# A change to a kernel

A Trainium2 kernel in Tile for eight cores. Each change is traced through the code before it is run; then its result is given, and at the end why.

## The inputs

From the reference program:

~~~python
kernel_name = 'mk_prb_d1_jaxref_r8_3ebd5c'
~~~

The reference program's inputs, by name, type and shape, before any split over the cores:

~~~text
L0_attn_hidden_states: bfloat16 [16, 512, 128]
L0_attn_Wq: bfloat16 [128, 128]
L0_attn_bq: bfloat16 [128]
L0_attn_Wk: bfloat16 [128, 128]
L0_attn_bk: bfloat16 [128]
L0_attn_Wv: bfloat16 [128, 128]
L0_attn_bv: bfloat16 [128]
L0_attn_Wo: bfloat16 [128, 128]
L0_attn_bo: bfloat16 [128]
L0_attn_rel_k: bfloat16 [41, 8]
L0_attn_rel_v: bfloat16 [41, 8]
L0_ffn_g1: bfloat16 [128]
L0_ffn_g2: bfloat16 [128]
L0_ffn_Wq: bfloat16 [128, 128]
L0_ffn_Wkc: bfloat16 [32, 128]
L0_ffn_Wvc: bfloat16 [32, 128]
L0_ffn_Wo: bfloat16 [128, 128]
L0_ffn_Wr: bfloat16 [8, 128]
L0_ffn_expert_bias: bfloat16 [8]
L0_ffn_sW1: bfloat16 [128, 128]
L0_ffn_sW2: bfloat16 [128, 128]
L0_ffn_sW3: bfloat16 [128, 128]
L0_ffn_eW1: bfloat16 [8, 128, 128]
L0_ffn_eW2: bfloat16 [8, 128, 128]
L0_ffn_eW3: bfloat16 [8, 128, 128]
~~~

## The kernel

This version passes the check below. Parts that the changes do not touch are left out, as marked.

~~~python
import numpy as np
import ml_dtypes
import concourse.tile as tile
import concourse.bass as bass
from concourse import mybir
F32 = mybir.dt.float32
F32R = mybir.dt.float32r
BF = mybir.dt.bfloat16
AF = mybir.ActivationFunctionType
OP = mybir.AluOpType
AX = mybir.AxisListType
BIG = 1e30
def input_shard_spec():
    return {"L0_attn_hidden_states": (("core_a", "core_b", "hbm"), None, None)}
def _consts():
    c = {}
    c["ident"] = np.eye(128)
    sel = np.zeros((128, 16, 32)); mr0 = np.zeros((128, 16, 32))
    for o in range(128):
        sel[o, o // 8, o % 8] = 1
        mr0[o, o // 8, 8:24] = 1
    c["sel"] = sel.reshape(128, 512); c["mr0"] = mr0.reshape(128, 512)
# ... lines 23 to 49 left out
    c["mbd"] = mbd.reshape(128, 32); c["seli"] = seli.reshape(128, 128)
    return c
def kernel(tc, ins, outs):
    nc = tc.nc
    V, A, G, T = nc.vector, nc.scalar, nc.gpsimd, nc.tensor
    def full(t):
        return t[tuple(slice(None) for _ in t.shape)]
    A_ = lambda n: full(ins["L0_attn_" + n])
    F_ = lambda n: full(ins["L0_ffn_" + n])
# ... lines 59 to 67 left out
    from contextlib import ExitStack
    RT32 = float(np.sqrt(32.0))
    with ExitStack() as es:
        P1 = es.enter_context(tc.sbuf_pool(name="p1", bufs=1))
        PA = es.enter_context(tc.sbuf_pool(name="pa", bufs=2))
        DP = es.enter_context(tc.tile_pool(name="dp", bufs=1, space=bass.MemoryType.DRAM))
        cur, kept = {}, {}
        def once(pool, shape, dt, name, **k):
            if name not in kept:
                kept[name] = pool.tile(shape, dt, name=name, **k)
            return kept[name]
        def ring(shape, dt=F32, name="S"):
            return cur["ps"].tile(shape, dt, name=name, tag="S", bufs=cur["nS"])
        def misc(shape, dt=F32, name="M"):
            return cur["ps"].tile(shape, dt, name=name, tag="M", bufs=cur["nM"])
        def avb(shape, name):
            return cur["ps"].tile(shape, F32, name=name, tag="AV", bufs=1)
        def mm(out, lhsT, rhs, start, stop=True, **k):
            T.matmul(out, lhsT=lhsT, rhs=rhs, start=start, stop=stop, skip_group_check=True, **k)
        cur.update(ps=es.enter_context(tc.psum_pool(name="ps", bufs=1)), nS=2, nM=3)
        def natural(t, b):
            return t[:, 512 * b:512 * b + 512].rearrange("d (p t) -> d t p", t=4)
        X = P1.tile([128, 8, 128], BF, name="X")
        for b in range(2):
            (nc.scalar if b else nc.sync).dma_start(out=X[:, 4 * b:4 * b + 4, :], in_=x[b].rearrange("(p q) e -> p q e", q=4))
        CF = P1.tile([128, 640], F32, name="CF")
        CB = P1.tile([128, w], BF, name="CB")
        C = {n: CB[:, offs[n][0]:offs[n][0] + offs[n][1]] for n in names}
        ID, IDF, MQ = C["ident"], CF[:, 0:128], CF[:, 128:640]
        def load(ap, shape, name, eng=nc.sync):
            t = P1.tile(shape, BF, name=name)
            eng.dma_start(out=t[:], in_=ap)
            return t
        nc.scalar.dma_start(out=CF[:], in_=cf_d[:, :])
        nc.scalar.dma_start(out=CB[:], in_=cb_d[:, :])
        fWq = load(F_("Wq"), [128, 128], "fWq")
        fWkc = load(F_("Wkc"), [32, 128], "fWkc")
        g12 = P1.tile([128, 2], BF, name="g12")
# ... lines 106 to 111 left out
        cols = P1.tile([128, 4], BF, name="cols")
# ... lines 113 to 120 left out
        bvb = P1.tile([128, 128], BF, name="bvb")
        nc.sync.dma_start(out=bvb[:], in_=A_("bv").partition_broadcast(128))
        rvb = P1.tile([128, 2, 8], BF, name="rvb")
        nc.sync.dma_start(out=rvb[:], in_=bass.AP(rvt, 0, [[0, 128], [320, 2], [1, 8]]))
        aWo = load(A_("Wo"), [128, 128], "aWo")
        bob = P1.tile([128, 128], BF, name="bob")
# ... lines 127 to 129 left out
        ebb = P1.tile([128, 8], BF, name="ebb")
        nc.sync.dma_start(out=ebb[:], in_=F_("expert_bias").partition_broadcast(128))
        Wn = {}
        for n in ("1", "3", "2"):
            t = P1.tile([128, 9, 128], BF, name="Wn" + n)
# ... lines 135 to 137 left out
        Qs = P1.tile([97, 4, 1024], BF, name="Qs", tag="u2")
        Ks = P1.tile([97, 1024], BF, name="Ks")
        wsrc = P1.tile([128, 512], BF, name="wsrc")
        V.memset(wsrc[:], 0.0)
        nc.gpsimd.dma_start(out=Ks[96:97, :], in_=rows_d[:, 0:1024])
        nc.gpsimd.dma_start(out=Qs[96:97, :, :].rearrange("p a b -> p (a b)"), in_=rows_d[:, 1024:5120])
        def warm(n, rhs):
            pj = ring([128, 512])
            for _ in range(n):
                mm(pj[:], wsrc[:, 0:128], rhs, True)
        warm(28, wsrc[:])
        neg = P1.tile([128, 16], F32, name="neg")
        G.memset(neg[:], -0.5)
        wup = P1.tile([128, 1], F32, name="wup")
        A.activation(out=wup[:], in_=neg[:, 0:1], func=AF.Exp)
        zf = P1.tile([128, 128], F32, name="zf")
        G.memset(zf[:], 0.0)
        G.memset(zf[:, 64:96], 1.0)
        VF = P1.tile([128, 2, 8, 128], F32R, name="VF", tag="u1")
        V.tensor_copy(out=VF[:, 0], in_=zf[:].unsqueeze(1).to_broadcast([128, 8, 128]))
        for s in range(4):
            V.tensor_copy(out=VF[:, 1, :, 32 * s:32 * s + 32],
                          in_=(zf[:, 64:96] if s == 3 else zf[:, 0:32]).unsqueeze(1).to_broadcast([128, 8, 32]))
        rkrep = P1.tile([41, 4, 32], BF, name="rkrep")
        TB = P1.tile([128, 4, 70], BF, name="TB")
        rwt = [P1.tile([128, 4, 4, 101], BF, name=f"rw{i}") for i in range(2)]
        NRS = 3
        rst = [P1.tile([128, 16 * 288 + 96], BF, name=f"rs{i}") for i in range(NRS)]
        st = P1.tile([128, 8, 6], F32, name="st")
        mv = P1.tile([128, 8, 2], F32, name="mv")
        vv = P1.tile([128, 2, 2, 4], F32, name="vv")
        nmr = P1.tile([128, 8], F32, name="nmr")
        xnb = P1.tile([128, 8, 128], BF, name="xnb", tag="xnb")
        nx = P1.tile([128, 8, 128], F32, name="nx")
        g12f = P1.tile([128, 2], F32, name="g12f")
        V.tensor_copy(out=g12f[:, 0:1], in_=g12[:, 0:1])
        nh = P1.tile([128, 1024], BF, name="nh")
        nl = P1.tile([128, 1024], BF, name="nl")
        xnT = P1.tile([128, 1024], BF, name="xnT")
        for b in range(2):
# ... lines 178 to 188 left out
            for t in range(4):
                V.tensor_scalar(out=nx[:, 4 * b + t, :], in0=X[:, 4 * b + t, :], scalar1=mv[:, 4 * b + t, 0:1],
                                scalar2=vv[:, b, 1, t:t + 1], op0=OP.subtract, op1=OP.mult)
                T.transpose(ptr[:, t, :], nx[:, 4 * b + t, :], IDF)
            A.activation(out=natural(nh, b), in_=ptr[:], func=AF.Identity, scale=g12f[:, 0:1])
            V.scalar_tensor_tensor(out=natural(nl, b), in0=ptr[:], scalar=g12f[:, 0:1], in1=natural(nh, b), op0=OP.mult, op1=OP.subtract)
        ptw = misc([128, 8, 128], BF)
        T.transpose(ptw[:, 0, :], fWq[:], ID)
        T.transpose(ptw[:, 1, 0:32], fWkc[:], ID[0:32, 0:32])
        T.transpose(ptw[:, 2, 0:32], fWvc[:], ID[0:32, 0:32])
        WqTr = P1.tile([128, 4, 3, 32], BF, name="WqTr")
        WkTr = P1.tile([128, 3, 32], BF, name="WkTr")
        WvfT = P1.tile([128, 32], BF, name="WvfT")
# ... lines 202 to 204 left out
        def fproj(b, h):
            cl = slice(512 * b, 512 * b + 512)
            wt = WkTr[:] if h < 0 else WqTr[:, h]
            dst = Ks[:, cl] if h < 0 else Qs[:, h, cl]
            lo = 32 if h < 0 else 64
            pq = misc([96, 512])
            mm(pq[:], wt.rearrange("p a b -> p (a b)"), nh[:, cl], True, False)
            mm(pq[:], wt.rearrange("p a b -> p (a b)"), nl[:, cl], False)
            A.copy(out=dst[0:96], in_=pq[:])
            V.tensor_tensor(out=dst[lo:lo + 32], in0=pq[lo:lo + 32], in1=dst[lo:lo + 32], op=OP.subtract)
        def fvals(b):
            pv = misc([128, 4, 32])
            for t in range(4):
                cl = slice(512 * b + t * 128, 512 * b + t * 128 + 128)
                mm(pv[:, t, :], nh[:, cl], WvfT[:], t == 0, False)
                mm(pv[:, t, :], nl[:, cl], WvfT[:], False)
            V.tensor_copy(out=VF[:, 0, 4 * b:4 * b + 4, 0:32], in_=pv[:])
            V.tensor_copy(out=VF[:, 1, 4 * b:4 * b + 4, 32:64], in_=pv[:])
# ... lines 223 to 225 left out
        WT = {n: P1.tile([128, 9, 128], BF, name="WT" + n) for n in ("1", "3", "2")}
        WofT = P1.tile([128, 128], F32, name="WofT")
        WrT = P1.tile([128, 8], BF, name="WrT")
        WvT = P1.tile([128, 128], BF, name="WvT")
        WoT = P1.tile([128, 128], BF, name="WoT")
        SELQ = P1.tile([128, 512], BF, name="SELQ")
        D = P1.tile([128, 1], F32, name="D")
        bqk = P1.tile([128, 8], F32, name="bqk")
        WqTx = P1.tile([128, 512], BF, name="WqTx")
        WkTx = P1.tile([128, 512], BF, name="WkTx")
        Qn = P1.tile([128, 2, 4, 512], BF, name="Qn")
        Kn = P1.tile([128, 2, 4, 512], BF, name="Kn")
        MT = P1.tile([128, 128 * 8], BF, name="MT")
        MR = P1.tile([128, 160], BF, name="MR")
        ML = P1.tile([128, 160], BF, name="ML")
        Va = P1.tile([128, 16, 17, 16], BF, name="Va")
        BV = P1.tile([128, 2, 16, 8], F32, name="BV")
        xn = nx
        RS = {}
        def late_memsets():
            with tc.issue_after(pw0.ins):
                late_memsets_()
# ... lines 248 to 262 left out
        def xnt(b):
            ptb = misc([128, 4, 128], BF)
            for t in range(4 * b, 4 * b + 4):
                A.activation(out=xnb[:, t, :], in_=X[:, t, :], func=AF.Identity, scale=vv[:, b, 0, t % 4:t % 4 + 1], bias=nmr[:, t:t + 1])
                T.transpose(ptb[:, t % 4, :], xnb[:, t, :], ID)
            A.copy(out=natural(xnT, b), in_=ptb[:])
        def selw():
            cf = P1.tile([128, 2], F32, name="cf_")
            V.tensor_copy(out=cf[:], in_=cols[:, 2:4])
            V.tensor_tensor(out=D[:], in0=cf[:, 0:1], in1=cf[:, 1:2], op=OP.subtract)
            V.scalar_tensor_tensor(out=SELQ[:], in0=C["mr0"], scalar=D[:], in1=C["sel"], op0=OP.mult, op1=OP.add)
            pwk = misc([128, 512])
            mm(pwk[:], aWk[:], C["sel"], True)
            A.copy(out=WkTx[:], in_=pwk[:])
            pwq = misc([128, 512])
            mm(pwq[:], aWq[:], SELQ[:], True)
            A.copy(out=WqTx[:], in_=pwq[:])
        def selb():
            pb = misc([128, 16])
            for hg in range(4):
                mm(pb[:, hg:hg + 1], SELQ[:, hg * 128:hg * 128 + 128], cols[:, 0:1], hg == 0)
            for hg in range(4):
                mm(pb[:, 4 + hg:5 + hg], C["sel"][:, hg * 128:hg * 128 + 128], cols[:, 1:2], False, False)
                mm(pb[:, 4 + hg:5 + hg], C["sel"][:, hg * 128:hg * 128 + 128], cols[:, 3:4], False)
            V.tensor_copy(out=bqk[:], in_=pb[:, 0:8])
        def qk(b, hg, k):
            pq = misc([128, 512])
            mm(pq[:], (WkTx if k else WqTx)[:, hg * 128:hg * 128 + 128], xnT[:, b * 512:b * 512 + 512], True)
            if k:
                V.scalar_tensor_tensor(out=Kn[:, b, hg, :], in0=pq[:], scalar=bqk[:, 4 + hg:5 + hg], in1=C["ind"], op0=OP.add, op1=OP.add)
            else:
                V.scalar_tensor_tensor(out=Qn[:, b, hg, :], in0=pq[:], scalar=bqk[:, hg:hg + 1], in1=MQ, op0=OP.add, op1=OP.mult)
        def reltabs():
            V.tensor_copy(out=rkrep[:, :, 0:8], in_=rk41[:].unsqueeze(1).to_broadcast([41, 4, 8]))
            pt_ = misc([128, 70])
            mm(pt_[:], rkrep[:].rearrange("p a b -> p (a b)"), C["ohk"][0:41, :], True)
            for g in range(4):
                V.tensor_copy(out=TB[32 * g:32 * g + 32, g, :], in_=pt_[32 * g:32 * g + 32, :])
# ... lines 301 to 303 left out
            ft = P1.tile([128, 4, 8], BF, name="ft")
            V.tensor_copy(out=ft[:], in_=pf_[:])
            fd = DP.tile([512, 8], BF, name="fd")
# ... lines 307 to 311 left out
        def wts1():
            p_ = misc([128, 4, 128], BF)
            T.transpose(p_[:, 0, :], aWv[:], ID)
            T.transpose(p_[:, 1, :], fWo[:], ID)
            T.transpose(p_[:, 2, :], aWo[:], ID)
            T.transpose(p_[:, 3, 0:8], fWr[:], ID[0:8, 0:8])
            V.tensor_copy(out=WvT[:], in_=p_[:, 0, :])
            V.tensor_copy(out=WofT[:], in_=p_[:, 1, :])
# ... lines 320 to 324 left out
        def vals(b):
            pvv = misc([128, 4, 128])
            for t in range(4):
                mm(pvv[:, t, :], xnT[:, (4 * b + t) * 128:(4 * b + t) * 128 + 128], WvT[:], t == 0)
            for v in range(2):
                V.tensor_tensor(out=Va[:, 8 * b + v:8 * b + 8:2, 0:16, 0:8], in0=pvv[:].rearrange("p t (h d) -> p t h d", d=8),
                                in1=BV[:, v].unsqueeze(1).to_broadcast([128, 4, 16, 8]), op=OP.add)
        def near(b, hg, qt):
            u = 4 * b + hg
            rw = rwt[u % 2]
            pr_ = misc([128, 280])
            mm(pr_[:], Qn[:, b, hg, qt * 128:qt * 128 + 128], TB[:].rearrange("p a b -> p (a b)"), True)
            (A.copy if u < 2 else V.tensor_copy)(out=rw[:, qt, :, 0:70], in_=pr_[:].rearrange("p (a b) -> p a b", a=4))
            if qt == 3:
                rd = once(DP, [128, 1616], BF, f"rd{u}")
                nc.sync.dma_start(out=rd[:], in_=rw[:].rearrange("p a b c -> p (a b c)"))
                rs = RS[u] = rst[u % NRS]
                rsv = rs[:, 0:16 * 288].rearrange("p (a c) -> p a c", c=288)
                for i in range(4):
                    src = bass.AP(rd[:].tensor, 32 * i * 1616 + 31, [[1615, 32], [101, 16], [1, 70]])
                    nc.sync.dma_start(out=rsv[32 * i:32 * i + 32, :, 96 + 32 * i + 13:96 + 32 * i + 83], in_=src)
        def moew(n, lo, hi):
            pa = misc([128, 8, 128], BF)
            for e in range(lo, hi):
                T.transpose(pa[:, e - lo, :], Wn[n][:, e, :], ID)
            A.copy(out=WT[n][:, lo:hi, :], in_=pa[:, 0:hi - lo, :])
        from functools import partial as F
        qcs, cms = {}, {}
        cpad = [P1.tile([128, 4, 4, 32], BF, name=f"cpad{i}") for i in range(2)]
        subs = {}
        def sub_a(u, g):
            b, hg = u // 4, u % 4
            if g == 0:
                cms[u] = PA.tile([128, 4, 4], F32, name="cm")
            s = subs[u, g] = misc([128, 4, 96])
            for qt in range(4):
                q0 = qt * 128
                lo = min(max(q0 - 32, 0), 320)
                mm(s[:, qt, :], Qn[32 * g:32 * g + 32, b, hg, q0:q0 + 128], Kn[32 * g:32 * g + 32, b, hg, lo:lo + 192:2], qt == 0, False)
        def sub_b(u, g):
            rs, s = RS[u], subs[u, g]
            for qt in range(4):
                q0 = qt * 128
                lo = min(max(q0 - 32, 0), 320)
                k0, k1 = max(q0 - 32, 0), min(q0 + 160, 512)
                base = (qt * 4 + g) * 288 + 96 + k0 - q0 + 32
                mm(s[:, qt, (k0 - lo) // 2:(k1 - lo) // 2], ID, rs[:, base:base + k1 - k0:2], False)
            V.tensor_reduce(out=cms[u][:, :, g], in_=s[:], axis=AX.X, op=OP.max)
        def set_c(u, off):
            b, hg = u // 4, u % 4
            cp = cpad[u % 2]
            V.tensor_scalar(out=cp[:, :, :, 24], in0=cms[u][:], scalar1=-1.0, scalar2=-off, op0=OP.mult, op1=OP.add)
            pc_ = misc([128, 4, 128])
            for qt in range(4):
                mm(pc_[:, qt, :], cp[:, qt].rearrange("p a b -> p (a b)"), ID, qt == 0)
            qc = qcs[u] = PA.tile([128, 512], BF, name="qc")
            V.tensor_tensor(out=qc[:], in0=pc_[:].rearrange("p a b -> p (a b)"), in1=Qn[:, b, hg, :], op=OP.add)
        pre = [F(fproj, 0, 2), F(fproj, 0, 3), F(xnt, 0), selw, selb, F(qk, 0, 0, 0), late_memsets, reltabs]
        pre += [F(near, 0, 0, qt) for qt in range(4)] + [F(fproj, 1, h) for h in (-1, 0, 1)] + [F(fvals, 1)] + [F(fproj, 1, h) for h in (2, 3)]
        pre += [F(qk, 0, 0, 1), F(qk, 0, 1, 0)] + [F(near, 0, 1, qt) for qt in range(4)] + [F(qk, 0, 1, 1), wts1, F(vals, 0)]
        pre += [F(f, 0, g) for g in range(4) for f in (sub_a, sub_b)] + [F(set_c, 0, 60.0), F(qk, 0, 2, 0), F(qk, 0, 2, 1)]
        class Filler:
            def __init__(self, items, slots):
                self.items, self.n, self.k, self.done = items, slots, 0, 0
            def __call__(self):
                self.k += 1
                upto = min(len(self.items), -(-len(self.items) * self.k // (self.n - 2)))
                while self.done < upto:
                    self.items[self.done]()
                    self.done += 1
        OA = P1.tile([128, 8, 4, 32], F32, name="OA")
        RR = P1.tile([128, 160], F32, name="RR")
        def ffn_out(b, pr, po):
            pe_ = PA.tile([128, 512], F32, name="pe_")
            V.tensor_copy(out=pe_[:], in_=po[:])
            pt3 = misc([128, 4, 128])
            for t in range(4):
                T.transpose(pt3[:, t, :], pe_[:, t:512:4], IDF)
            rl = RR[:, 128 + 16 * b + 8 * pr:136 + 16 * b + 8 * pr].rearrange("p (t h) -> p t h", t=4)
            V.reciprocal(out=rl, in_=pt3[:, :, 64:128:32])
            V.tensor_tensor(out=OA[:, 4 * b:4 * b + 4, 2 * pr:2 * pr + 2, :],
                            in0=pt3[:, :, 0:64].rearrange("p t (h d) -> p t h d", h=2),
                            in1=rl.unsqueeze(3).to_broadcast([128, 4, 2, 32]), op=OP.mult)
        fill = Filler(pre, 16)
        for b in range(2):
            for pr in range(2):
                po = avb([128, 512], "po")
                for kt in range(4):
                    s = ring([128, 2, 512])
                    for j in range(2):
                        h = 2 * pr + j
                        mm(s[:, j, :], Ks[:, b * 512 + kt * 128:b * 512 + kt * 128 + 128], Qs[:, h, b * 512:b * 512 + 512], True)
                    p = PA.tile([128, 2, 512], F32R, name="pfx", tag="pt", bufs=6)
                    A.activation(out=p[:], in_=s[:], func=AF.Exp, scale=1.0 / RT32)
                    for j in range(2):
                        mm(po[:], VF[:, j, b * 4 + kt, :], p[:, j, :], kt == 0 and j == 0, kt == 3 and j == 1)
                    fill()
                ffn_out(b, pr, po)
        X2 = OA[:].rearrange("p t h d -> p t (h d)")
        ss = P1.tile([128, 2, 8], F32, name="ss")
        junk = P1.tile([128, 128], F32, name="junk")
        lg = P1.tile([128, 8, 8], F32, name="lg")
        tk = P1.tile([128, 8, 8], F32, name="tk")
        CBR = {}
        OTs = {}
        def res_a(b):
            po2 = misc([128, 4, 128])
            for t in range(4):
                T.transpose(po2[:, t, :], OA[:, 4 * b + t].rearrange("p h d -> p (h d)"), IDF)
            OT = PA.tile([128, 4, 128], F32, name="OT", tag="pe_")
            A.copy(out=OT[:], in_=po2[:])
            OTs[b] = OT
        def res_b(b):
            OT = OTs[b]
# ... lines 439 to 452 left out
        def res2_a(b):
            cl = slice(512 * b, 512 * b + 512)
            pt2 = misc([128, 4, 128])
            for t in range(4):
                T.transpose(pt2[:, t, :], nx[:, 4 * b + t, :], IDF)
            p2 = pt2[:].rearrange("p a b -> p (a b)")
            A.activation(out=nh[:, cl], in_=p2, func=AF.Identity, scale=g12f[:, 1:2])
            V.scalar_tensor_tensor(out=nl[:, cl], in0=p2, scalar=g12f[:, 1:2], in1=nh[:, cl], op0=OP.mult, op1=OP.subtract)
        def res2_b(b):
            pl = misc([128, 4, 8])
            for t in range(4):
                tok = slice(512 * b + 128 * t, 512 * b + 128 * t + 128)
                mm(pl[:, t, :], nh[:, tok], WrT[:], t == 0, False)
                mm(pl[:, t, :], nl[:, tok], WrT[:], False)
            V.tensor_tensor(out=lg[:, 4 * b:4 * b + 4, :], in0=pl[:], in1=ebb[:].unsqueeze(1).to_broadcast([128, 4, 8]), op=OP.add)
            for t in range(4 * b, 4 * b + 4):
                V.max(out=tk[:, t, :], in_=lg[:, t, :])
        rts = {}
        def route_a():
# ... lines 472 to 474 left out
            V.tensor_tensor(out=rt[:, 0], in0=lg[:], in1=t1b, op=OP.subtract)
            A.activation(out=rt[:, 1], in_=rt[:, 0], func=AF.Exp)
            rz = once(P1, [128, 6, 8], F32, "rz")
            V.tensor_tensor(out=rz[:, 1, :].unsqueeze(2), in0=tk[:, :, 1:2], in1=tk[:, :, 0:1], op=OP.subtract)
            A.activation(out=rz[:, 1, :], in_=rz[:, 1, :], func=AF.Exp)
            V.tensor_reduce(out=rz[:, 0, :], in_=rt[:, 1], axis=AX.X, op=OP.add)
            V.reciprocal(out=rz[:, 0, :], in_=rz[:, 0, :])
            V.scalar_tensor_tensor(out=rz[:, 1, :], in0=rz[:, 1, :], scalar=-1.0, in1=rz[:, 0, :], op0=OP.add, op1=OP.mult)
            A.activation(out=rz[:, 1, :], in_=rz[:, 1, :], func=AF.Exp)
            V.tensor_scalar(out=rz[:, 2, :], in0=rz[:, 1, :], scalar1=1.0, scalar2=None, op0=OP.add)
            V.reciprocal(out=rz[:, 2, :], in_=rz[:, 2, :])
# ... lines 486 to 494 left out
        def route_b():
            cmb = rts["cmb"]
            pc = misc([64, 128], BF)
            T.transpose(pc[:], cmb[:], ID)
            cmT = once(P1, [64, 128], BF, "cmT")
            V.tensor_copy(out=cmT[:], in_=pc[:])
            cd = once(DP, [64, 128], BF, "cd")
            nc.sync.dma_start(out=cd[:], in_=cmT[:])
            for b in range(2):
                cbr = once(P1, [128, 8, 512], BF, f"CBR{b}", tag=f"u{b + 1}")
                nc.sync.dma_start(out=cbr[:], in_=cd[:].rearrange("(e t) q -> e (t q)", e=8)[:, b * 512:b * 512 + 512].partition_broadcast(128))
                CBR[b] = cbr
        def xbias():
            G.tensor_tensor(out=X2[:], in0=X2[:], in1=X[:], op=OP.add)
            G.tensor_tensor(out=X2[:], in0=X2[:], in1=bob[:].unsqueeze(1).to_broadcast([128, 8, 128]), op=OP.add)
        ob = P1.tile([128, 8, 128], BF, name="ob", tag="xnb")
        PD = P1.tile([128, 4, 16, 168], BF, name="PD")
        xes, ats = {}, {}
        def unit(u, plan, delay=False):
            b, hg = u // 4, u % 4
            qc, rs = qcs[u], RS[u]
            xt = avb([128, 512], "xt")
            def av(kt, pt):
                n1 = 128 * (kt + 1)
                for v, q0, q1 in ((1, 0, n1), (0, n1, 512)):
                    for g in range(4):
                        h = 4 * hg + g
                        if q1 > q0:
                            mm(xt[32 * g:32 * g + 32, q0:q1], Va[:, 2 * (4 * b + kt) + v, h:h + 2, :].rearrange("p a b -> p (a b)"),
                               pt[:, g, q0:q1], kt == 0 and v == 1, False, tile_position=(0, 32 * g))
            def hot():
                for g in range(4):
                    mm(xt[32 * g:32 * g + 32, :], wsrc[:, 0:32], wsrc[:], False, False, tile_position=(0, 32 * g))
            def keep(kt, pt):
                q0 = max(0, kt * 128 - 20)
                q1 = min(512, kt * 128 + 148)
                G.tensor_copy(out=PD[:, kt, 4 * hg:4 * hg + 4, q0 - kt * 128 + 20:q1 - kt * 128 + 20], in_=pt[:, :, q0:q1])
            prev, pts = None, []
            for kt in range(4):
                pl = plan[kt]
                pt = PA.tile([128, 4, 512], BF, name="pt", tag="pt", bufs=6)
                for f in pl.get("R", []):
                    f()
                ss_ = [ring([128, 2, 512]) for _ in range(2)]
                for g in range(4):
                    mm(ss_[g // 2][:, g % 2, :], Kn[32 * g:32 * g + 32, b, hg, kt * 128:kt * 128 + 128], qc[32 * g:32 * g + 32, :], True, False)
                for gp in range(2):
                    s = ss_[gp]
                    for j in range(2):
                        g = 2 * gp + j
                        def rel(qt, c, q0, q1):
                            base = (qt * 4 + g) * 288 + 96 + c
                            mm(s[:, j, qt * 128 + q0:qt * 128 + q1], rs[:, base:base + 128], ID[:, q0:q1], False)
                        rel(kt, 32, 0, 128)
                        if kt < 3:
                            rel(kt + 1, -96, 0, 32)
                        if kt > 0:
                            rel(kt - 1, 160, 108, 128)
                    A.activation(out=pt[:, 2 * gp:2 * gp + 2, :], in_=s[:], func=AF.Exp)
                if not delay:
                    keep(kt, pt)
                for f in pl.get("F", []):
                    f()
                if prev is not None:
                    av(*prev)
                for f in pl.get("C", []):
                    f()
                prev = (kt, pt)
                pts.append(prev)
            if delay:
                for p in pts:
                    keep(*p)
            last = prev
            def finish():
                av(*last)
                if hg == 0:
                    xes[b] = PA.tile([128, 4, 512], BF, name="xe")
                V.tensor_copy(out=xes[b][:, hg, :], in_=xt[:])
            return finish
        def tail(b, qt):
            st_ = {}
            t_ = 4 * b + qt
            def band():
                bd = misc([128, 16, 32])
                first = [True] * 4
                sets = [(qt, 20 + 4 * (8 * i + jj), i, jj, MT, 124 - 4 * (8 * i + jj)) for jj in range(8) for i in range(4)]
                l = [(qt - 1, 148 + 4 * jj, 0, jj, ML, 124 - 4 * jj - 108) for jj in range(0, 5)] if qt > 0 else []
                r = [(qt + 1, 4 * (jj - 3), 3, jj, MR, 124 - 4 * (24 + jj)) for jj in range(3, 8)] if qt < 3 else []
                for k in range(5):
                    sets += l[k:k + 1] + r[k:k + 1]
                for kt, col, i, jj, mt, s0 in sets:
                    mm(bd[32 * i:32 * i + 32, :, 4 * jj:4 * jj + 4], mt[:, 8 * s0:8 * s0 + 32], PD[:, kt, :, col:col + 4],
                       first[i], False, tile_position=(0, 32 * i))
                    first[i] = False
                u4 = st_["u4"] = PA.tile([128, 16, 32], BF, name="u4", tag="u4", bufs=4)
                V.tensor_tensor(out=u4[:], in0=bd[:], in1=C["mbd"].unsqueeze(1).to_broadcast([128, 16, 32]), op=OP.mult)
            def comp():
                u4 = st_["u4"]
                xc = misc([128, 4, 128])
                for i in range(4):
                    for g in range(4):
                        mm(xc[32 * g:32 * g + 32, :, 32 * i:32 * i + 32], C["seli"][:, 32 * i:32 * i + 32],
                           u4[:, g:16:4, :], i == 0, False, tile_position=(0, 32 * g))
                xf = st_["xf"] = PA.tile([128, 4, 128], BF, name="xf")
                V.tensor_tensor(out=xf[:], in0=xc[:], in1=xes[b][:, :, qt * 128:qt * 128 + 128], op=OP.add)
            def norm():
                xf = st_["xf"]
                pn = misc([128, 16, 32], BF)
                for hg in range(4):
                    T.transpose(pn[:, 4 * hg:4 * hg + 4, :].rearrange("p a b -> p (a b)"), xf[:, hg, :], ID)
                ra = RR[:, 16 * t_:16 * t_ + 16]
                V.reciprocal(out=ra, in_=pn[:, :, 8])
                an = st_["an"] = PA.tile([128, 16, 8], BF, name="an")
                V.tensor_tensor(out=an[:], in0=pn[:, :, 0:8], in1=ra.unsqueeze(2).to_broadcast([128, 16, 8]), op=OP.mult)
            def back():
                pa_ = misc([128, 128], BF)
                T.transpose(pa_[:], st_["an"][:].rearrange("p a b -> p (a b)"), ID)
                if qt == 0:
                    ats[b] = PA.tile([128, 512], BF, name="aT")
                (A.copy if b else V.tensor_copy)(out=ats[b][:, 128 * qt:128 * qt + 128], in_=pa_[:])
            def wo():
                pw_ = misc([128, 128])
                mm(pw_[:], ats[b][:, qt:512:4], WoT[:], True)
                V.tensor_tensor(out=X2[:, t_, :], in0=pw_[:], in1=X2[:, t_, :], op=OP.add)
            return [band, comp, norm, back, wo]
        def mix(*lists):
            keyed = [((i + 0.5) / len(l), k, f) for k, l in enumerate(lists) for i, f in enumerate(l)]
            return [f for _, _, f in sorted(keyed, key=lambda t: (t[0], t[1]))]
        def gather(lo, hi, pool, tag):
            n = (hi - lo) * 128
            every = pool.tile([128, 8, n], BF, name="every", tag=tag, **({"bufs": 6} if tag == "pt" else {}))
            with tc.collective(replica_groups=[list(range(8))], shared_outs=[every[:]], sems=1) as cc:
                (recv,) = cc.sems
                cc.remote_dma_broadcast_einops(every[:], ob[:, lo:hi, :].rearrange("p t e -> p (t e)"), remote_sem=recv,
                                               repeat="R p f -> S p R f")
                cc.wait_inc(recv, 16, acquire=[every[:]])
            b, q = lo // 4, lo % 4
            dst = full(outs[0]).rearrange("(r b) (p q) e -> b p r (q e)", b=2, q=4)[b][:, :, q * 128:q * 128 + n]
            for k, eng in ((0, nc.sync), (1, nc.scalar if hi == 8 else nc.sync)):
                eng.dma_start(out=dst[:, 4 * k:4 * k + 4, :], in_=every[:, 4 * k:4 * k + 4, :])
        t0 = [tail(0, qt) for qt in range(4)]
        extra = {0: {1: [F(res_a, 0)], 2: [F(res_b, 0)], 3: [F(xnt, 1)]},
                 1: {0: [F(res_a, 1)], 1: [F(res_b, 1), xbias], 2: [F(vals, 1)], 3: [F(res2_a, 0)]},
# ... lines 638 to 644 left out
        with tc.manual_schedule(engines={mybir.EngineType.PE}):
            for u in range(8):
# ... lines 647 to 654 left out
                if u < 7:
# ... lines 656 to 658 left out
                    plan[3]["F"] += [F(set_c, u + 1, 60.0)]
                for k, fs in extra.get(u, {}).items():
                    plan[k]["F"] += fs
                if u < 5:
                    plan[3]["F"] += [F(qk, (u + 3) // 4, (u + 3) % 4, 0), F(qk, (u + 3) // 4, (u + 3) % 4, 1)]
                fin = unit(u, plan, u == 4)
            fin()
        for n in ("1", "3", "2"):
            moew(n, 8, 9)
        def moe(pieces, items, deep=False):
            groups = ((8,), (0, 1), (2, 3), (4, 5), (6, 7))
            units = [(p, es) for p in pieces for es in groups]
            fill = Filler(items, len(units) + 1)
            pms, pend = {}, []
            def down(p, es, h):
                b, t0_ = p
                if es == groups[0]:
                    pms[p] = avb([128, 2, 128], "pm") if t0_ == 0 else misc([128, 2, 128])
                pm = pms[p]
                for j, e in enumerate(es):
                    for t in range(2):
                        mm(pm[:, t, :], h[:, j, t * 128:t * 128 + 128], WT["2"][:, e, :], e == 8 and t == 0, e == 7)
                if es == groups[-1]:
                    V.tensor_tensor(out=ob[:, 4 * b + t0_:4 * b + t0_ + 2, :], in0=pm[:], in1=X2[:, 4 * b + t0_:4 * b + t0_ + 2, :], op=OP.add)
            for k, (p, es) in enumerate(units):
                b, t0_ = p
                n = len(es)
                tok = slice(b * 512 + t0_ * 128, b * 512 + t0_ * 128 + 256)
                if deep and k % 3 == 2:
                    a_, b_ = misc([128, 2, 256]), misc([128, 2, 256])
                    a_, b_ = a_[:, 0:n], b_[:, 0:n]
                else:
                    ab = ring([128, 2, 2, 256])
                    a_, b_ = ab[:, 0, 0:n], ab[:, 1, 0:n]
                for j, e in enumerate(es):
                    mm(a_[:, j, :], WT["1"][:, e, :], nh[:, tok], j == 0)
                for j, e in enumerate(es):
                    mm(b_[:, j, :], WT["3"][:, e, :], nh[:, tok], j == 0)
                hm = PA.tile([128, 4, 2, 256], BF, name="hm", tag="pt", bufs=6)
                sa, h = hm[:, 0, 0:n], hm[:, 1, 0:n]
                A.activation(out=sa, in_=a_, func=AF.Silu)
                if n == 2 and (not deep or es in ((0, 1), (4, 5))):
                    A.copy(out=hm[:, 3], in_=b_)
                    b_ = hm[:, 3]
                V.tensor_tensor(out=h, in0=b_, in1=sa, op=OP.mult)
                if n == 2:
                    h2 = hm[:, 2]
                    (G if not deep and es == (0, 1) else V).tensor_tensor(
                        out=h2, in0=h, in1=CBR[b][:, es[0]:es[0] + 2, t0_ * 128:t0_ * 128 + 256], op=OP.mult)
                    h = h2
                pend.append((p, es, h))
                fill()
                if len(pend) > 2 + deep:
                    down(*pend.pop(0))
            for x in pend:
                down(*x)
        def exact_ffn(b, pr):
            cl = slice(512 * b, 512 * b + 512)
            V.memset(Ks[96:97, cl], 1.0)
            VX = PA.tile([128, 2, 4, 128], F32R, name="VX", tag="pt", bufs=6)
            QX = PA.tile([97, 4, 512], BF, name="QX", tag="pt", bufs=6)
            V.tensor_copy(out=VX[:, 0], in_=zf[:].unsqueeze(1).to_broadcast([128, 4, 128]))
            for s in range(4):
                V.tensor_copy(out=VX[:, 1, :, 32 * s:32 * s + 32],
                              in_=(zf[:, 64:96] if s == 3 else zf[:, 0:32]).unsqueeze(1).to_broadcast([128, 4, 32]))
            pv = misc([128, 4, 32])
            for t in range(4):
                c2 = slice(512 * b + t * 128, 512 * b + t * 128 + 128)
                mm(pv[:, t, :], nh[:, c2], WvfT[:], t == 0, False)
                mm(pv[:, t, :], nl[:, c2], WvfT[:], False)
            V.tensor_copy(out=VX[:, 0, :, 0:32], in_=pv[:])
            V.tensor_copy(out=VX[:, 1, :, 32:64], in_=pv[:])
            cp = cpad[0]
            for j in range(2):
                pq = misc([96, 512])
                wt = WqTr[:, 2 * pr + j].rearrange("p a b -> p (a b)")
                mm(pq[:], wt, nh[:, cl], True, False)
                mm(pq[:], wt, nl[:, cl], False)
                A.copy(out=QX[0:96, j, :], in_=pq[:])
                V.tensor_tensor(out=QX[64:96, j, :], in0=pq[64:96], in1=QX[64:96, j, :], op=OP.subtract)
                pc_ = misc([97, 4, 128])
                for t in range(4):
                    s = misc([128, 512])
                    mm(s[:], QX[0:96, j, 128 * t:128 * t + 128], Ks[0:96, cl], True)
                    mx = PA.tile([128, 1], F32, name="mx")
                    V.tensor_reduce(out=mx[:], in_=s[:], axis=AX.X, op=OP.max)
                    V.tensor_scalar(out=cp[:, t, 3, 24:25], in0=mx[:], scalar1=-1.0, scalar2=None, op0=OP.mult)
                    mm(pc_[:, t, :], cp[:, t].rearrange("p a b -> p (a b)")[:, 24:121], ID, t == 0)
                V.tensor_copy(out=QX[96:97, j, :], in_=pc_[96:97].rearrange("p a b -> p (a b)"))
            po = avb([128, 512], "po")
            for kt in range(4):
                s = ring([128, 2, 512])
                for j in range(2):
                    mm(s[:, j, :], Ks[:, b * 512 + kt * 128:b * 512 + kt * 128 + 128], QX[:, j, :], True)
                p = PA.tile([128, 2, 512], F32R, name="pfx", tag="pt", bufs=6)
                A.activation(out=p[:], in_=s[:], func=AF.Exp, scale=1.0 / RT32)
                for j in range(2):
                    mm(po[:], VX[:, j, kt, :], p[:, j, :], kt == 0 and j == 0, kt == 3 and j == 1)
            ffn_out(b, pr, po)
        def exact_c(u):
            b, hg = u // 4, u % 4
            for qt in range(4):
                near(b, hg, qt)
            rs = RS[u]
            cms[u] = PA.tile([128, 4, 4], F32, name="cm")
            for qt in range(4):
                for g in range(4):
                    s = misc([128, 512])
                    q0 = qt * 128
                    k0, k1 = max(q0 - 32, 0), min(q0 + 160, 512)
                    base = (qt * 4 + g) * 288 + 96 + k0 - q0 + 32
                    mm(s[:], Qn[32 * g:32 * g + 32, b, hg, q0:q0 + 128], Kn[32 * g:32 * g + 32, b, hg, :], True, False)
                    mm(s[:, k0:k1], ID, rs[:, base:base + k1 - k0], False)
                    V.tensor_reduce(out=cms[u][:, qt, g:g + 1], in_=s[:], axis=AX.X, op=OP.max)
            set_c(u, 0.0)
        def exact():
            for b in range(2):
                cl = slice(512 * b, 512 * b + 512)
                ptr = misc([128, 4, 128])
                for t in range(4):
                    V.tensor_scalar(out=nx[:, 4 * b + t, :], in0=X[:, 4 * b + t, :], scalar1=mv[:, 4 * b + t, 0:1],
                                    scalar2=vv[:, b, 1, t:t + 1], op0=OP.subtract, op1=OP.mult)
                    T.transpose(ptr[:, t, :], nx[:, 4 * b + t, :], IDF)
                A.activation(out=natural(nh, b), in_=ptr[:], func=AF.Identity, scale=g12f[:, 0:1])
                V.scalar_tensor_tensor(out=natural(nl, b), in0=ptr[:], scalar=g12f[:, 0:1], in1=natural(nh, b), op0=OP.mult, op1=OP.subtract)
            for i in range(2):
                V.memset(cpad[i][:], 0.0)
            for b in range(2):
                for pr in range(2):
                    exact_ffn(b, pr)
            V.memset(cpad[0][:], 0.0)
            for t in range(8):
                V.tensor_scalar(out=xn[:, t, :], in0=X[:, t, :], scalar1=mv[:, t, 0:1], scalar2=vv[:, t // 4, 0, t % 4:t % 4 + 1],
                                op0=OP.subtract, op1=OP.mult)
            for b in range(2):
                res_a(b)
                res_b(b)
            xbias()
            for b in range(2):
                res2_a(b)
                res2_b(b)
            route_a()
            route_b()
            for u in range(8):
                exact_c(u)
                unit(u, [{}] * 4)()
                if u % 4 == 3:
                    for fs in zip(*[tail(u // 4, qt) for qt in range(4)]):
                        for f in fs:
                            f()
            moe([(0, 0), (0, 2)], [])
        def unsafe():
            ok = P1.tile([128, 160], F32, name="ok")
            cnt = P1.tile([128, 1], F32, name="cnt")
            V.tensor_scalar(out=ok[:], in0=RR[:], scalar1=1e-35, scalar2=None, op0=OP.is_gt)
            V.scalar_tensor_tensor(out=ok[:], in0=RR[:], scalar=1e28, in1=ok[:], op0=OP.is_lt, op1=OP.mult, accum_out=cnt[:])
            pk = misc([1, 1])
            mm(pk[:], cnt[:], zf[:, 64:65], True)
            flag = P1.tile([1, 1], mybir.dt.int32, name="flag")
            V.tensor_scalar(out=flag[:], in0=pk[:], scalar1=-1.0, scalar2=160.0 * 128, op0=OP.mult, op1=OP.add)
            return nc.values_load(flag[0:1, 0:1], min_val=0, max_val=160 * 128)
        tails = [tail(1, qt) for qt in range(4)]
        with tc.manual_schedule(engines={mybir.EngineType.PE}):
            moe([(0, 0), (0, 2)], mix(tails[0], tails[1], tails[2], tails[3]))
        with tc.If(unsafe() > 0, preferred_fallthrough_block=False):
            exact()
        gather(0, 4, P1, "u1")
        with tc.manual_schedule(engines={mybir.EngineType.PE}):
            moe([(1, 0), (1, 2)], [], True)
        gather(4, 6, PA, "pt")
        gather(6, 8, PA, "pt")
~~~

## The check

Each version is built for the chip and then run in the instruction-level simulator with its race detector on. The run must end, and the outputs must be finite and agree with the reference within bounds. A version can fail by a data race, a semaphore race, a deadlock, NaN or inf, wrong values, a read of memory that it has not written, or a refusal by the build. The simulator fills memory that was never written with NaN and refuses most reads of bytes that still belong to an earlier tile. Tile gives a tile its slot at its first write; tiles of one tag take their slots in the order in which the code first writes them, while other ready work may be reordered; a deadlock over slots is found when the kernel is built.

## Change 1, to the kernel above

~~~diff
--- before.py
+++ after.py
@@ -84,7 +84,7 @@
             return cur["ps"].tile(shape, F32, name=name, tag="AV", bufs=1)
         def mm(out, lhsT, rhs, start, stop=True, **k):
             T.matmul(out, lhsT=lhsT, rhs=rhs, start=start, stop=stop, skip_group_check=True, **k)
-        cur.update(ps=es.enter_context(tc.psum_pool(name="ps", bufs=1)), nS=2, nM=3)
+        cur.update(ps=es.enter_context(tc.psum_pool(name="ps", bufs=1)), nS=5, nM=2)
         def natural(t, b):
             return t[:, 512 * b:512 * b + 512].rearrange("d (p t) -> d t p", t=4)
         X = P1.tile([128, 8, 128], BF, name="X")
@@ -410,12 +410,12 @@
             for pr in range(2):
                 po = avb([128, 512], "po")
                 for kt in range(4):
-                    s = ring([128, 2, 512])
+                    p = PA.tile([128, 2, 512], F32R, name="pfx", tag="pt", bufs=6)
                     for j in range(2):
                         h = 2 * pr + j
-                        mm(s[:, j, :], Ks[:, b * 512 + kt * 128:b * 512 + kt * 128 + 128], Qs[:, h, b * 512:b * 512 + 512], True)
-                    p = PA.tile([128, 2, 512], F32R, name="pfx", tag="pt", bufs=6)
-                    A.activation(out=p[:], in_=s[:], func=AF.Exp, scale=1.0 / RT32)
+                        s = ring([128, 512])
+                        mm(s[:], Ks[:, b * 512 + kt * 128:b * 512 + kt * 128 + 128], Qs[:, h, b * 512:b * 512 + 512], True)
+                        A.activation(out=p[:, j, :], in_=s[:], func=AF.Exp, scale=1.0 / RT32)
                     for j in range(2):
                         mm(po[:], VF[:, j, b * 4 + kt, :], p[:, j, :], kt == 0 and j == 0, kt == 3 and j == 1)
                     fill()
@@ -535,22 +535,20 @@
                 pt = PA.tile([128, 4, 512], BF, name="pt", tag="pt", bufs=6)
                 for f in pl.get("R", []):
                     f()
-                ss_ = [ring([128, 2, 512]) for _ in range(2)]
+                ss_ = [ring([128, 512]) for _ in range(4)]
                 for g in range(4):
-                    mm(ss_[g // 2][:, g % 2, :], Kn[32 * g:32 * g + 32, b, hg, kt * 128:kt * 128 + 128], qc[32 * g:32 * g + 32, :], True, False)
-                for gp in range(2):
-                    s = ss_[gp]
-                    for j in range(2):
-                        g = 2 * gp + j
-                        def rel(qt, c, q0, q1):
-                            base = (qt * 4 + g) * 288 + 96 + c
-                            mm(s[:, j, qt * 128 + q0:qt * 128 + q1], rs[:, base:base + 128], ID[:, q0:q1], False)
-                        rel(kt, 32, 0, 128)
-                        if kt < 3:
-                            rel(kt + 1, -96, 0, 32)
-                        if kt > 0:
-                            rel(kt - 1, 160, 108, 128)
-                    A.activation(out=pt[:, 2 * gp:2 * gp + 2, :], in_=s[:], func=AF.Exp)
+                    mm(ss_[g][:], Kn[32 * g:32 * g + 32, b, hg, kt * 128:kt * 128 + 128], qc[32 * g:32 * g + 32, :], True, False)
+                for g in range(4):
+                    s = ss_[g]
+                    def rel(qt, c, q0, q1):
+                        base = (qt * 4 + g) * 288 + 96 + c
+                        mm(s[:, qt * 128 + q0:qt * 128 + q1], rs[:, base:base + 128], ID[:, q0:q1], False)
+                    rel(kt, 32, 0, 128)
+                    if kt < 3:
+                        rel(kt + 1, -96, 0, 32)
+                    if kt > 0:
+                        rel(kt - 1, 160, 108, 128)
+                    A.activation(out=pt[:, g, :], in_=s[:], func=AF.Exp)
                 if not delay:
                     keep(kt, pt)
                 for f in pl.get("F", []):
@@ -617,9 +615,9 @@
                 mm(pw_[:], ats[b][:, qt:512:4], WoT[:], True)
                 V.tensor_tensor(out=X2[:, t_, :], in0=pw_[:], in1=X2[:, t_, :], op=OP.add)
             return [band, comp, norm, back, wo]
-        def mix(*lists):
-            keyed = [((i + 0.5) / len(l), k, f) for k, l in enumerate(lists) for i, f in enumerate(l)]
-            return [f for _, _, f in sorted(keyed, key=lambda t: (t[0], t[1]))]
+        def skew(tails):
+            keyed = sorted((i + qt if i < 4 else 8, qt, i) for qt in range(4) for i in range(5))
+            return [tails[qt][i] for _, qt, i in keyed]
         def gather(lo, hi, pool, tag):
             n = (hi - lo) * 128
             every = pool.tile([128, 8, n], BF, name="every", tag=tag, **({"bufs": 6} if tag == "pt" else {}))
@@ -673,7 +671,7 @@
             def down(p, es, h):
                 b, t0_ = p
                 if es == groups[0]:
-                    pms[p] = avb([128, 2, 128], "pm") if t0_ == 0 else misc([128, 2, 128])
+                    pms[p] = misc([128, 2, 128]) if deep and t0_ else avb([128, 2, 128], "pm")
                 pm = pms[p]
                 for j, e in enumerate(es):
                     for t in range(2):
@@ -684,12 +682,7 @@
                 b, t0_ = p
                 n = len(es)
                 tok = slice(b * 512 + t0_ * 128, b * 512 + t0_ * 128 + 256)
-                if deep and k % 3 == 2:
-                    a_, b_ = misc([128, 2, 256]), misc([128, 2, 256])
-                    a_, b_ = a_[:, 0:n], b_[:, 0:n]
-                else:
-                    ab = ring([128, 2, 2, 256])
-                    a_, b_ = ab[:, 0, 0:n], ab[:, 1, 0:n]
+                a_, b_ = ring([128, 2, 256])[:, 0:n], ring([128, 2, 256])[:, 0:n]
                 for j, e in enumerate(es):
                     mm(a_[:, j, :], WT["1"][:, e, :], nh[:, tok], j == 0)
                 for j, e in enumerate(es):
@@ -747,11 +740,11 @@
                 V.tensor_copy(out=QX[96:97, j, :], in_=pc_[96:97].rearrange("p a b -> p (a b)"))
             po = avb([128, 512], "po")
             for kt in range(4):
-                s = ring([128, 2, 512])
+                p = PA.tile([128, 2, 512], F32R, name="pfx", tag="pt", bufs=6)
                 for j in range(2):
-                    mm(s[:, j, :], Ks[:, b * 512 + kt * 128:b * 512 + kt * 128 + 128], QX[:, j, :], True)
-                p = PA.tile([128, 2, 512], F32R, name="pfx", tag="pt", bufs=6)
-                A.activation(out=p[:], in_=s[:], func=AF.Exp, scale=1.0 / RT32)
+                    s = ring([128, 512])
+                    mm(s[:], Ks[:, b * 512 + kt * 128:b * 512 + kt * 128 + 128], QX[:, j, :], True)
+                    A.activation(out=p[:, j, :], in_=s[:], func=AF.Exp, scale=1.0 / RT32)
                 for j in range(2):
                     mm(po[:], VX[:, j, kt, :], p[:, j, :], kt == 0 and j == 0, kt == 3 and j == 1)
             ffn_out(b, pr, po)
@@ -803,9 +796,8 @@
                 exact_c(u)
                 unit(u, [{}] * 4)()
                 if u % 4 == 3:
-                    for fs in zip(*[tail(u // 4, qt) for qt in range(4)]):
-                        for f in fs:
-                            f()
+                    for f in skew([tail(u // 4, qt) for qt in range(4)]):
+                        f()
             moe([(0, 0), (0, 2)], [])
         def unsafe():
             ok = P1.tile([128, 160], F32, name="ok")
@@ -819,7 +811,7 @@
             return nc.values_load(flag[0:1, 0:1], min_val=0, max_val=160 * 128)
         tails = [tail(1, qt) for qt in range(4)]
         with tc.manual_schedule(engines={mybir.EngineType.PE}):
-            moe([(0, 0), (0, 2)], mix(tails[0], tails[1], tails[2], tails[3]))
+            moe([(0, 0), (0, 2)], skew(tails))
         with tc.If(unsafe() > 0, preferred_fallthrough_block=False):
             exact()
         gather(0, 4, P1, "u1")
~~~

### Trace

1. Hunks in diff order.
   - `cur.update(...)`: `nS` 2 to 5, `nM` 3 to 2, in PSUM pool "ps".
   - Main FFN loop: `ring([128, 2, 512])` becomes a `ring([128, 512])` per `j`, with one exp per `j` into `p[:, j, :]`.
   - `unit`: two two-bank score tiles become four one-bank tiles, with one exp per `g`.
   - `mix` is removed and `skew` added.
   - `down`: `pms[p]` comes from tag AV unless `deep and t0_`.
   - `moe` unit: `a_` and `b_` become two one-bank S tiles, and the deep misc branch goes.
   - `exact_ffn`: same split as the main loop.
   - `exact`: `zip` order becomes `skew`.
   - The first `moe` call takes `skew(tails)` instead of `mix(...)`.

2. PSUM space. Before, S was 2 slots of 2·512·4 = 4096 bytes (4 banks), M 3 and AV 1, which makes 8. After, the S tiles are `[128, 512]` F32 and `[128, 2, 256]` F32, both 2048 bytes: 5 + 2 + 1 = 8 banks. The Trainium skill's PSUM page gives 8 banks of 2 KiB per partition. Does any printed `ring` call keep the two-bank shape? `warm` asks for `[128, 512]`; every other printed call is rewritten. M tiles such as `[128, 8, 128]` BF are also 2048 bytes. Exactly full, and it fits.

3. Main FFN loop. For b=0, pr=0, kt=0: j=0 writes S slot 0 and exp fills `p[:, 0, :]`; j=1 uses slot 1 and fills `p[:, 1, :]`. kt=1 takes slots 2 and 3, kt=2 slots 4 and 0, and slot 0 waits for its kt=0 exp, which depends only on an earlier matmul. The last trip (kt=3 of b=1, pr=1) follows the same cycle. Each `mm(po[:], VF[...], p[:, j, :], ...)` reads a half written by its own exp, tracked by Tile. The "pt" slot is still first taken by exp j=0, so the order in that tag is unchanged. All bytes of `p` read are written.

4. `unit` scores. At kt=0, four tiles take slots 0 to 3, each opened by `mm(ss_[g][:], ..., True, False)` over 512 columns, a whole bank. At kt=1, g=0 takes slot 4, and g=1 needs slot 0, freed by exp g=0 of kt=0. Can PE in manual order block that exp? Its last inputs are the `rel` matmuls for g=0, already ahead in PE order, so no cycle. `rel` closes over `s` and `g` but is called inside the same iteration, so the values are right. Columns match: qt=3 ends at 512; kt=0 with `rel(1, -96, 0, 32)` writes 128 to 160. The four K=32 row-tile matmuls wrote four separate banks before as well, since `[128, 2, 512]` put each `j` in its own bank; no two share a bank now. The four exps fill all of `pt[:, g, :]` before `keep` and `av` read it.

5. `skew` order. Keys are `i + qt` for i<4, and 8 for `wo`. The list runs band0; comp0, band1; norm0, comp1, band2; back0, norm1, comp2, band3; back1, norm2, comp3; back2, norm3; back3; wo0 to wo3. Twenty items. `wo` reads `ats[b][:, qt:512:4]`, columns from all four backs; back3 has key 6, before 8. back0 creates `ats[b]` ahead of back1. Every band precedes its comp, every comp its norm. The dependency order holds.

6. Could two M slots deadlock in the tails? Each of bd, xc, pn, pa_ and pw_ is emptied inside its own item. `xf` has 2 slots: comp2's add waits for norm0's transposes, which precede comp2 in PE order. `an` has 2: norm2 waits for back0, also earlier. `u4` has 4 for four bands. The removed order ran comp0 to comp3 before any norm, so xc2 sat waiting for norm0 while xc3 and pn0 took slots: three M tiles. The skewed order removes that demand in both `moe` and `exact`.

7. Other M users with two slots. `sub_a` holds a tile until `sub_b`; in `pre` they are adjacent, and a `fill()` boundary may put only `ffn_out`'s `pt3` between: two live. `selw`'s pwk is copied out before it is needed again. In `exact_ffn`, `s` for t=0 is written first, then `pc_`; for t=1, `s` reuses the slot emptied by `tensor_reduce`: two live, and `pq` has been read by then. In `exact_c` each `s` is reduced at once. The lists at lines 638 to 658 that place sub_a/sub_b and the `t0` items inside the units are left out, so how many M tiles are live there, and whether `mix` is named there, cannot be settled.

8. `down` with AV. First call: pieces (0,0) and (0,2), both from AV with one slot. Units 0 to 4 belong to the first and 5 to 9 to the second; `pend.pop(0)` keeps that order, so down for unit 5 follows down for unit 4, whose `V.tensor_tensor(out=ob...)` reads `pm`. Is that add stuck behind later PE work? It needs `pm` and X2 rows 0 and 1, while the tails' `wo` writes rows 4 to 7. So unit 5's first matmul can proceed. In the deep call, (1,0) takes AV and (1,2) an M slot with no tails running. `xt` of unit 7 is copied out by `fin()` before the first `pm`. No circular wait.

9. `moe` a/b tiles. Unit 0 takes slots 0, 1; unit 1 slots 2, 3; unit 2 slots 4, 0, waiting on unit 0's Silu. Unit 9 has the same wait on an earlier unit. `a_` is first written before `b_`, the order of creation. `j == 0` opens its own bank; j=1 lands on cleared bits and overwrites, as the skill's PSUM page describes for disjoint columns after one `first_mm`. Where `b_` stays in PSUM, `V.tensor_tensor(out=h, in0=b_, in1=sa)` has one PSUM input and `sa` in SBUF, legal on VectorE. For n=1 all slices are one wide.

10. Weighing. No semaphore or DRAM access moves, and arithmetic per element is the same; only grouping and order change. The riskiest new access is the second `pm` in the single AV slot, closed by FIFO `pend` and the add before it; next is M with two slots, closed in the printed items by one live tile per item plus at most one `sub`. The remaining doubt is the unprinted unit plan, where a third live M tile would block the manual PE order. The forecast is a pass.

Verdict before the run: it passes the check (chance of passing: 77 in 100).

### Result

The version passed the check.

## Why change 1 passed

A near version deadlocked:

~~~text
concourse.bass_interp.DeadlockException: Deadlock detected!
Tile every_6337 (needed by I-6339, InstRemoteDMABroadcastHostgenTriggerAnt from kernel.py::624) is waiting for a slot of tag 'u1' of pool 'p1' (bufs=1); all of that tag's slots are held by CBR0_1757.
Tile xf_2989 (needed by I-2990, InstTensorTensor from kernel.py::597) is waiting for a slot of tag 'xf' (without tag= or offset=, a tile's tag is its name) of pool 'pa' (bufs=2); all of that tag's slots are held by xf_2940, xf_2970.
[cut]
~~~

From that version to this one:

~~~diff
--- before.py
+++ after.py
@@ -616,7 +616,7 @@
                 V.tensor_tensor(out=X2[:, t_, :], in0=pw_[:], in1=X2[:, t_, :], op=OP.add)
             return [band, comp, norm, back, wo]
-        def mix(*lists):
-            keyed = [((i + 0.5) / len(l), k, f) for k, l in enumerate(lists) for i, f in enumerate(l)]
-            return [f for _, _, f in sorted(keyed, key=lambda t: (t[0], t[1]))]
+        def skew(tails):
+            keyed = sorted((i + qt if i < 4 else 8, qt, i) for qt in range(4) for i in range(5))
+            return [tails[qt][i] for _, qt, i in keyed]
         def gather(lo, hi, pool, tag):
             n = (hi - lo) * 128
@@ -672,5 +672,5 @@
                 b, t0_ = p
                 if es == groups[0]:
-                    pms[p] = avb([128, 2, 128], "pm") if t0_ == 0 else misc([128, 2, 128])
+                    pms[p] = misc([128, 2, 128]) if deep and t0_ else avb([128, 2, 128], "pm")
                 pm = pms[p]
                 for j, e in enumerate(es):
@@ -797,7 +797,6 @@
                 unit(u, [{}] * 4)()
                 if u % 4 == 3:
-                    for fs in zip(*[tail(u // 4, qt) for qt in range(4)]):
-                        for f in fs:
-                            f()
+                    for f in skew([tail(u // 4, qt) for qt in range(4)]):
+                        f()
             moe([(0, 0), (0, 2)], [])
         def unsafe():
@@ -813,5 +812,5 @@
         tails = [tail(1, qt) for qt in range(4)]
         with tc.manual_schedule(engines={mybir.EngineType.PE}):
-            moe([(0, 0), (0, 2)], mix(tails[0], tails[1], tails[2], tails[3]))
+            moe([(0, 0), (0, 2)], skew(tails))
         with tc.If(unsafe() > 0, preferred_fallthrough_block=False):
             exact()
~~~

Two M slots hold in the tails because `skew` runs `norm` of `qt` before `comp` of `qt+2`. `xf` has two buffers, so comp2's add needs norm0 to have read the first `xf`.

The near version used `mix`: with four equal lists it issues all bands, comp0 to comp3, then norm0. Tensor-engine order is fixed by `manual_schedule`. xc2 then waits for an `xf` slot, xc3 takes the second M slot, and norm0's `pn`, which would release `xf`, has none. The message shows this wait at `InstTensorTensor`: `xf_2989` waits while `xf_2940` and `xf_2970` hold the slots.

The ids fit comp0, comp1, comp2 in the first `moe`. A comp has 16 matmuls, one add and two tiles, 19 ids; one unit of two experts adds 11, giving 30. The message names line 597, the add in `comp`, but not its caller. In `exact` both gaps would be 19, and the left-out `t0` lines are the same in the version that passed, so the ids point to the first `moe`. `every_6337` waiting on `CBR0_1757` is likely a consequence.

With `nM=3` the old kernel held xc2, xc3 and pn0 together. In `exact`, the old `zip` has the same order; not run separately. The `pms` change is not shown to be needed.

The rule, slots freed only by later work in a fixed order, comes from code and message. A deadlock at build yields no program.

On a chip. No chip run of this version is shown, and a pass in the simulator leaves that open.

The trace in hindsight. The forecast was right. Step 6 decided it: it checked that norm0 precedes comp2, and said the removed order needs "three M tiles", which is what the near run bears out. Step 10 ranks the second `pm` in AV as riskiest, while the near run points at M and `xf`. Step 7 rested on left-out lines for the unit plan; the pass settles that no third live M tile blocks there, and that `mix` is not called there.

To carry over. When a change lowers the slots of a PSUM tag under a manual engine order, count the tiles live at once together with the `bufs` of the SBUF tiles that drain them, and check that each release precedes the next demand in that order.
